# Splitting the next expert's weights into high and low parts on the Scalar and Vector engines instead of GpSimd

A Trainium2 kernel in raw Bass, reviewed for correctness before it was run.

## The reference

~~~python
import numpy as np
import jax
import jax.numpy as jnp
def _softmax(x, axis=-1):
    return jax.nn.softmax(x, axis=axis)
def _gelu(x):
    return jax.nn.gelu(x, approximate=True)
def _silu(x):
    return jax.nn.silu(x)
def _sigmoid(x):
    return jax.nn.sigmoid(x)
def _layernorm(x, axis=-1, eps=1e-05):
    m = jnp.mean(x, axis=axis, keepdims=True)
    v = jnp.var(x, axis=axis, keepdims=True)
    return (x - m) / jnp.sqrt(v + eps)
def _scatter_add(tgt, idx, src, axis=0):
    return tgt.at[idx].add(src)
def _segment_sum(src, seg, n):
    return jax.ops.segment_sum(src, seg, n)
kernel_name = 'mk_seq_preln_d1_jaxref_r4_21166e'
def setup_inputs(seed: int=0):
    np.random.seed(seed)
    _w = jnp.asarray
    def _L0_attn_setup():
        import jax, jax.numpy as jnp
        import numpy as np
        N_EMBED = 512
        N_HEAD = 16
        HEAD_DIM = N_EMBED // N_HEAD
        BATCH, SEQ = (2, 512)
        def _rotate_half(t):
            d = t.shape[-1] // 2
            x1, x2 = (t[..., :d], t[..., d:])
            return jnp.concatenate([-x2, x1], axis=-1)
        key = jax.random.key(seed)
        k1, k2, k3 = jax.random.split(key, 3)
        x = jax.random.normal(k1, (BATCH, SEQ, N_EMBED), dtype=jnp.float32)
        w_attn = jax.random.normal(k2, (N_EMBED, (N_HEAD + 2) * HEAD_DIM), dtype=jnp.float32) * N_EMBED ** (-0.5)
        w_out = jax.random.normal(k3, (N_EMBED, N_EMBED), dtype=jnp.float32) * N_EMBED ** (-0.5)
        return {'x': x, 'w_attn': w_attn, 'w_out': w_out}
    _L0_attn_in = _L0_attn_setup()
    def _L0_ffn_setup():
        import jax, jax.numpy as jnp
        import numpy as np
        SEQ, BS, D, F, E = (256, 2, 512, 512, 8)
        key = jax.random.key(seed)
        ks = jax.random.split(key, 8)
        s = 0.02
        return {'hidden_states': jax.random.normal(ks[0], (SEQ, BS, D), jnp.float32), 'router_w': jax.random.normal(ks[1], (D, E), jnp.float32) * s, 'gate_w': jax.random.normal(ks[2], (E, D, F), jnp.float32) * s, 'up_w': jax.random.normal(ks[3], (E, D, F), jnp.float32) * s, 'down_w': jax.random.normal(ks[4], (E, F, D), jnp.float32) * s, 'shared_gate_w': jax.random.normal(ks[5], (D, F), jnp.float32) * s, 'shared_up_w': jax.random.normal(ks[6], (D, F), jnp.float32) * s, 'shared_down_w': jax.random.normal(ks[7], (F, D), jnp.float32) * s}
    _L0_ffn_in = _L0_ffn_setup()
    _d = {'L0_attn_x': _L0_attn_in['x'], 'L0_attn_w_attn': _L0_attn_in['w_attn'], 'L0_attn_w_out': _L0_attn_in['w_out'], 'L0_ffn_router_w': _L0_ffn_in['router_w'], 'L0_ffn_gate_w': _L0_ffn_in['gate_w'], 'L0_ffn_up_w': _L0_ffn_in['up_w'], 'L0_ffn_down_w': _L0_ffn_in['down_w'], 'L0_ffn_shared_gate_w': _L0_ffn_in['shared_gate_w'], 'L0_ffn_shared_up_w': _L0_ffn_in['shared_up_w'], 'L0_ffn_shared_down_w': _L0_ffn_in['shared_down_w']}
    _x0 = _d['L0_attn_x']
    _d['L0_attn_x'] = jax.random.normal(jax.random.fold_in(jax.random.key(seed), 1), (8, 512, 512), dtype=_x0.dtype)
    del _x0
    return _d
def reference(L0_attn_x, L0_attn_w_attn, L0_attn_w_out, L0_ffn_router_w, L0_ffn_gate_w, L0_ffn_up_w, L0_ffn_down_w, L0_ffn_shared_gate_w, L0_ffn_shared_up_w, L0_ffn_shared_down_w):
    def _L0_attn_ref(x, w_attn, w_out):
        import jax, jax.numpy as jnp
        import numpy as np
        N_EMBED = 512
        N_HEAD = 16
        HEAD_DIM = N_EMBED // N_HEAD
        BATCH, SEQ = (2, 512)
        def _rotate_half(t):
            d = t.shape[-1] // 2
            x1, x2 = (t[..., :d], t[..., d:])
            return jnp.concatenate([-x2, x1], axis=-1)
        B, T, E = x.shape
        H, hd = (N_HEAD, HEAD_DIM)
        qkv = x @ w_attn
        q = qkv[..., :H * hd].reshape(B, T, H, hd).transpose(0, 2, 1, 3)
        k = qkv[..., H * hd:(H + 1) * hd].reshape(B, T, 1, hd).transpose(0, 2, 1, 3)
        v = qkv[..., (H + 1) * hd:].reshape(B, T, 1, hd).transpose(0, 2, 1, 3)
        pos = 10000.0 ** ((-2.0 * jnp.arange(0, hd, 2, dtype=jnp.float32) - 1.0) / hd)
        angles = jnp.arange(T, dtype=jnp.float32)[:, None] * pos[None, :]
        rot = jnp.concatenate([angles, angles], axis=-1)
        cos, sin = (jnp.cos(rot), jnp.sin(rot))
        q = q * cos + _rotate_half(q) * sin
        k = k * cos + _rotate_half(k) * sin
        scores = jnp.matmul(q, jnp.swapaxes(k, -1, -2)) * hd ** (-0.5)
        attn = jax.nn.softmax(scores, axis=-1)
        out = jnp.matmul(attn, v)
        out = out.transpose(0, 2, 1, 3).reshape(B, T, E)
        return out @ w_out
    def _L0_ffn_ref(hidden_states, router_w, gate_w, up_w, down_w, shared_gate_w, shared_up_w, shared_down_w):
        import jax, jax.numpy as jnp
        import numpy as np
        SEQ, BS, D, F, E = (256, 2, 512, 512, 8)
        S, B, Dm = hidden_states.shape
        x = hidden_states.reshape(-1, Dm)
        logits = x @ router_w
        expert_idx = jnp.argmax(logits, axis=-1)
        score = jax.nn.sigmoid(jnp.max(logits, axis=-1))
        xs = x * score[:, None]
        n_experts = router_w.shape[1]
        out = jnp.zeros_like(x)
        for e in range(n_experts):
            m = (expert_idx == e)[:, None]
            xe = jnp.where(m, xs, 0.0)
            h = jax.nn.silu(xe @ gate_w[e]) * (xe @ up_w[e])
            out = out + jnp.where(m, h @ down_w[e], 0.0)
        shared = jax.nn.silu(x @ shared_gate_w) * (x @ shared_up_w) @ shared_down_w
        return (out + shared).reshape(S, B, Dm)
    x = L0_attn_x
    x = x + _L0_attn_ref(_layernorm(x, axis=-1), L0_attn_w_attn, L0_attn_w_out)
    x = x + _L0_ffn_ref(_layernorm(x, axis=-1), L0_ffn_router_w, L0_ffn_gate_w, L0_ffn_up_w, L0_ffn_down_w, L0_ffn_shared_gate_w, L0_ffn_shared_up_w, L0_ffn_shared_down_w)
    return x
_drawn_inputs = setup_inputs
def setup_inputs(seed=0):
    import zlib
    import numpy as np
    out = dict(_drawn_inputs(seed))
    spreads = {}
    factors = {'L0_ffn_router_w': 2.862,
     'L0_ffn_gate_w': 2.704,
     'L0_ffn_up_w': 2.676,
     'L0_ffn_down_w': 2.676}
    for name, (base, spread) in spreads.items():
        noise = np.random.default_rng([zlib.crc32(name.encode()), seed]).standard_normal(out[name].shape)
        drawn = base * np.exp(spread * noise) if base else spread * noise
        out[name] = jnp.asarray(drawn.astype(out[name].dtype))
    for name, factor in factors.items():
        out[name] = (out[name] * factor).astype(out[name].dtype)
    return out
~~~

## The kernel before

This version passed the check below.

Parts that the change does not touch are left out, as marked.

~~~python
import concourse.bass as bass
from concourse import mybir
from contextlib import ExitStack
F32 = mybir.dt.float32
F32R = mybir.dt.float32r
BF16 = mybir.dt.bfloat16
I32 = mybir.dt.int32
U32 = mybir.dt.uint32
ALU = mybir.AluOpType
ACT = mybir.ActivationFunctionType
AX = mybir.AxisListType
P = 128
B, T, D = 8, 512, 512
H, HD = 16, 32
KC = D // P
TT = T // P
GH = P // HD
G = H // GH
NQ = 1 + G
QKV = NQ * P
SCALE = HD ** -0.5
EPS = 1e-5
SROWS = 3 * HD + 1
HALF_SWAP = [(i + HD // 2) % HD for i in range(HD)]
def static_zero(b):
    return isinstance(b, int) and b == 0
class Counter:
    def __init__(self, sem, per):
        self.sem, self.per = sem, per
    def wait(self, eng, b, k):
        v = b * self.per + k
        if not isinstance(v, int) or v > 0:
            eng.wait_ge(self.sem, v)
RING = 3
C_FIRST = 2
USES = {"C": range(C_FIRST, C_FIRST + TT), "T": range(H * KC)}
PER_BANK = {s: [sum(u % RING == k for u in r) for k in range(RING)] for s, r in USES.items()}
A_USES = KC + NQ
C_TILE = 2 * GH
C_STEP = 2
def ring_bank(stage, u):
    return USES[stage][u] % RING
def ring_count(stage, b, u, bank=None):
# ... lines 44 to 47 left out
    return b * (PER_BANK["T"][k] + PER_BANK["C"][k]) + here
def ring_wait(eng, sems, stage, b, u):
    eng.wait_ge(sems[ring_bank(stage, u)], ring_count(stage, b, u))
def ring_take(eng, free, stage, b, u):
    n = ring_count(stage, b, u) - 1
    if not isinstance(n, int) or n > 0:
        eng.wait_ge(free[ring_bank(stage, u)], n)
def ring_wait_all(eng, sems, stage, b, u):
    for k in range(RING):
        eng.wait_ge(sems[k], ring_count(stage, b, u, k))
def terms(pairs):
    two = [(a, c) for (a, _), (c, _) in pairs] + [(l, c) for (_, l), (c, _) in pairs] + \
# ... lines 60 to 65 left out
def attention(nc, x, w_attn, w_out, rope, q_dram, x1):
    with ExitStack() as ctx:
        def sb(name, shape, dt=F32):
            return ctx.enter_context(nc.sbuf_tensor(name, shape, dt))
        def sem(name):
            return ctx.enter_context(nc.semaphore(name))
# ... lines 72 to 102 left out
        ps_s = ctx.enter_context(nc.psum_tensor("ps_s", [P, 2, T], F32))
        ps_ring = ctx.enter_context(nc.psum_tensor("ps_ring", [P, RING, 512], F32))
        ps_o = ctx.enter_context(nc.psum_tensor("ps_o", [P, T], F32))
        ps_sum = ctx.enter_context(nc.psum_tensor("ps_sum", [P, T], F32))
        ps_x = ctx.enter_context(nc.psum_tensor("ps_x", [P, 512], F32))
        RAW = (H + 2) * HD
# ... lines 109 to 148 left out
        block = ctx.enter_context(nc.Block())
        def batches(eng, batch):
            batch(0, True, False)
            with eng.Fori(1, B - 1) as b:
                batch(b, False, False)
            batch(B - 1, False, True)
        KV = NQ - 1
        XT_SLOT = 2 * GH
        def projected(s):
            return s - (XT_SLOT + 2)
        def slot_stored(eng, b, p):
            q_out[p % 2].wait(eng, b, 32 * (p // 2))
        @block.sync
        def _(sp):
# ... lines 163 to 220 left out
        def _(pool):
# ... lines 222 to 235 left out
            def add_pairs(b, h):
                slot, j = h % (2 * GH), h % GH
                sum_done.wait(pool, b, h // GH)
                for k in range(2):
                    ring_wait_all(pool, free, "T", b, h * KC + 2 * k + 1)
                    pool.tensor_tensor(psums[:, j, k, :], probs[:, slot, 2 * k, :], probs[:, slot, 2 * k + 1, :],
                                       ALU.add).then_inc(pair_ok.sem, 1)
            def output(b):
                for g in range(G):
                    oT_hi.wait(pool, b, g + 1)
                    pool.tensor_tensor(xT_lo[:, g, :], o_all[:, g, :], xT_hi[:, g, :].bitcast(F32),
                                       ALU.subtract).then_inc(oT_lo.sem, 1)
            def batch(b, first, last):
                if not first:
# ... lines 250 to 265 left out
        def _(act):
            def copy(out, in_, scale=1.0):
                return act.activation(out, in_, ACT.Copy, scale=scale)
            def normalise(b, t):
# ... lines 270 to 275 left out
            act.wait_ge(raw_q_in, 16)
            copy(wq_hi[:, :, 0:D], raw_q[:, :, 0:D]).then_inc(w_hi_ok, 1)
            for r in range(3):
                copy(wq_hi[:, :, D + r * HD:D + (r + 1) * HD], raw_q[:, :, D:D + HD]).then_inc(w_hi_ok, 1)
            copy(wq_hi[:, :, D + 3 * HD:QKV], raw_q[:, :, D + HD:D + 2 * HD]).then_inc(w_hi_ok, 1)
            act.wait_ge(raw_o_in, 16)
            copy(wo_hi[:, :, :], raw_o).then_inc(w_hi_ok, 1)
            def transposed(b, c):
                a_full.wait(act, b, c + 1)
                copy(xT_hi[:, c, :], ps_s[:, c % 2, :]).then_inc(xt_hi.sem, 1)
            def raw(b, p):
                a_full.wait(act, b, KC + p + 1)
                if p == 0:
                    shift_in.wait(act, b, 0)
                swap_ok.wait(act, b, p)
                copy(q_raw[:, :], ps_s[:, (KC + p) % 2, :]).then_inc(raw_ok.sem, 1)
            def high(b, p, first):
                rot_ok.wait(act, b, p + 1)
# ... lines 294 to 297 left out
                if p == KV:
                    copy(k_stack[0:2 * HD, :], q_rot[0:2 * HD, p % 2, :]).then_inc(k_ok.sem, 1)
                    copy(q_hi[2 * HD:3 * HD, p % 2, :], q_rot[2 * HD:3 * HD, p % 2, :]).then_inc(hi_ok.sem, 1)
                else:
                    copy(q_hi[:, p % 2, :], q_rot[:, p % 2, :]).then_inc(hi_ok.sem, 1)
            def output(b, g, last):
                if g == 0 and not last:
                    a_full.wait(act, b + 1, A_USES)
                o_ok.wait(act, b, g + 1)
                copy(xT_hi[:, g, :], o_all[:, g, :]).then_inc(oT_hi.sem, 1)
            def values(b):
                x_full.wait(act, b, 1)
                pv_done.wait(act, b, 0)
                copy(val[:, :, :], ps_x[:, :].rearrange("p (t d) -> p t d", d=P)[:, :, 3 * HD:P]).then_inc(x_free.sem, 1)
            def shifts(b, g):
                x_full.wait(act, b, 1 + g + 1)
                shift_in.wait(act, b, 16 * g)
                copy(neg_max, ps_x[0:GH * TT, 0:P], scale=-1.0).then_inc(x_free.sem, 1)
            def exps(b, h, first, chunks):
                if not (first and h < 2 * GH) and h % GH == 0 and chunks[0] == 0:
# ... lines 318 to 358 left out
        def _(dve):
            def minus(out, a, b):
                return dve.tensor_tensor(out, a, b.bitcast(F32), ALU.subtract)
            def normalise_stats(b):
# ... lines 363 to 369 left out
                ln_stats.wait(dve, b, 2 * TT)
                dve.tensor_scalar(vareps[:, :], mv[:, :, 1], EPS, None, ALU.add).then_inc(ln_stats.sem, 1)
            def normalise_bias(b):
                ln_rstd.wait(dve, b, 1)
# ... lines 374 to 378 left out
            dve.wait_ge(w_hi_ok, 6)
            minus(wq_lo[:, :, 0:D], raw_q[:, :, 0:D], wq_hi[:, :, 0:D]).then_inc(w_lo_ok, 1)
            for r in range(3):
                cols = slice(D + r * HD, D + (r + 1) * HD)
                minus(wq_lo[:, :, cols], raw_q[:, :, D:D + HD], wq_hi[:, :, cols]).then_inc(w_lo_ok, 1)
            minus(wq_lo[:, :, D + 3 * HD:QKV], raw_q[:, :, D + HD:D + 2 * HD],
                  wq_hi[:, :, D + 3 * HD:QKV]).then_inc(w_lo_ok, 1)
            minus(wo_lo[:, :, :], raw_o, wo_hi[:, :, :]).then_inc(w_lo_ok, 1)
            dve.wait_ge(rope_in, 16)
            def transposed(b, c):
                xt_hi.wait(dve, b, c + 1)
                minus(xT_lo[:, c, :], ps_s[:, c % 2, :], xT_hi[:, c, :]).then_inc(a_free.sem, 1)
            def swap(b, p):
                rot_ok.wait(dve, b, p)
# ... lines 393 to 396 left out
            def rotate(b, p):
                a_free.wait(dve, b, KC + p + 1)
                sin_ok.wait(dve, b, p + 1)
                dve.tensor_tensor(q_rot[:, p % 2, :], q_rot[:, p % 2, :], q_swap[:, :],
                                  ALU.add).then_inc(rot_ok.sem, 1)
            def low(b, p):
                hi_ok.wait(dve, b, p + 1)
# ... lines 404 to 406 left out
                else:
                    minus(q_lo[:, p % 2, :], q_rot[:, p % 2, :], q_hi[:, p % 2, :]).then_inc(lo_ok.sem, 1)
            def residual(b, t):
                xr_in[t % 2].wait(dve, b, 16 * (t // 2 + 1))
                ring_wait(dve, full, "C", b, t)
                dve.tensor_tensor(xres[:, t % 2, :], ps_ring[:, ring_bank("C", t), :], xres[:, t % 2, :],
                                  ALU.add).then_inc(free[ring_bank("C", t)], 1)
            def due_residual(b, n):
                t, rest = divmod(n - 1 - C_TILE, KC * 3 // C_STEP)
# ... lines 416 to 622 left out
E, F = 8, 512
NT = B * T // P
ET = NT + E
RING4 = 4
REGION = B * T + P
NULL_ROW = E * REGION
SORTED_ROWS = NULL_ROW + P
ROW = 2 * D + 16
MATS = 3
EULER = 2.718281828459045
def experts(nc, x1, w_router, w_gate, w_up, w_down, ws_gate, ws_up, ws_down, rows, out):
    with ExitStack() as ctx:
        def sb(name, shape, dt=F32):
            return ctx.enter_context(nc.sbuf_tensor(name, shape, dt))
        def ps(name, cols=512):
            return ctx.enter_context(nc.psum_tensor(name, [P, 512], F32))
        def sem(name):
            return ctx.enter_context(nc.semaphore(name))
# ... lines 641 to 681 left out
        place_sum = sb("place_sum", [P, 1])
        mark_v = sb("mark_v", [P, 1])
        mark_p = sb("mark_p", [P, RING4 + 2])
        counts = sb("counts", [P, E])
        steps128 = sb("steps128", [P, E, NT])
        over = sb("over", [P, E, NT])
        tiles_of = sb("tiles_of", [P, E])
        tile_end = sb("tile_end", [P, E])
        jump = sb("jump", [P, E])
        tile_no = sb("tile_no", [P, ET, E])
        passed = sb("passed", [P, ET, E])
        weighted_p = sb("weighted_p", [P, ET, E])
        tabf = sb("tabf", [P, 6, ET])
        tab = sb("tab", [P, 5, ET], I32)
        EID, ODD, FIRST, BASE, FETCH, TMP = range(6)
        filler = sb("filler", [P, ROW])
        fill_at = sb("fill_at", [P, E])
        fill_row = sb("fill_row", [P, E], U32)
        lane = sb("lane", [P, 1])
        ps_g, ps_u, ps_xt, ps_ht, ps_y, ps_l, ps_k = (
            ps(f"ps_{n}") for n in ("g", "u", "xt", "ht", "y", "l", "k"))
        raw_in, fetched = sem("raw_in"), sem("fetched")
        wr_in, wr_ok = sem("wr_in"), sem("wr_ok")
        cst, cst_v = sem("cst"), sem("cst_v")
        sh_hi, sh_lo = sem("sh_hi"), sem("sh_lo")
        e_hi, e_lo = sem("e_hi"), sem("e_lo")
        xt_in = [Counter(sem(f"xt_in{k}"), 16) for k in range(RING4)]
        row_io = [Counter(sem(f"row_io{k}"), 16) for k in range(RING4)]
        row_in = [Counter(sem(f"row_in{k}"), 16) for k in range(RING4)]
        y_io = [Counter(sem(f"y_io{k}"), 16) for k in range(RING4)]
        stat_ok = Counter(sem("stat_ok"), 3)
        inv_ok = Counter(sem("inv_ok"), 1)
        xn_ok = Counter(sem("xn_ok"), 1)
        g_full, u_full, x_full, h_full, y_full, l_full, k_full = (
            Counter(sem(f"{n}_full"), 1) for n in ("g", "u", "x", "h", "y", "l", "k"))
        silu_ok, xhi_ok, hhi_ok = (Counter(sem(n), 1) for n in ("silu_ok", "xhi_ok", "hhi_ok"))
        xlo_ok, hlo_ok, hid_ok, y_ok = (Counter(sem(n), 1) for n in ("xlo_ok", "hlo_ok", "hid_ok", "y_ok"))
        route = Counter(sem("route"), 6)
        exp_ok = Counter(sem("exp_ok"), 1)
        score_ok = Counter(sem("score_ok"), 2)
        xs_ok = Counter(sem("xs_ok"), 2)
        placed = Counter(sem("placed"), 5)
        token_ok = Counter(sem("token_ok"), 1)
        carried = Counter(sem("carried"), 1)
        table = sem("table")
        table_ok = sem("table_ok")
        count_ps, fill_io, fill_ok = sem("count_ps"), sem("fill_io"), sem("fill_ok")
        block = ctx.enter_context(nc.Block())
        def tiles(eng, t0, count, step):
            for k in range(RING4):
                step(t0 + k, k, k == 0, False)
            with eng.Fori(t0 // RING4 + 1, (t0 + count) // RING4 - 1) as i:
                for k in range(RING4):
                    step(i * RING4 + k, k, False, False)
            for k in range(RING4):
                step(t0 + count - RING4 + k, k, False, k == RING4 - 1)
        def ring_dma(eng, counters, t, k, done):
            v = (t - k) * (16 // RING4) + 16 * done
            if not isinstance(v, int) or v > 0:
                eng.wait_ge(counters[k].sem, v)
        @block.sync
        def _(sp):
            for m, w in enumerate((ws_gate, ws_up, ws_down)):
                sp.dma_start(raw[:, m, :, :], w.rearrange("(c p) n -> p c n", p=P)).then_inc(raw_in, 16)
            sp.dma_start(wr[:, :, :], w_router.rearrange("(c p) n -> p c n", p=P)).then_inc(wr_in, 16)
            def load_x(t, k, first, last):
                if not isinstance(t, int) or t >= RING4:
                    y_ok.wait(sp, t, 1 - RING4)
                sp.dma_start(xt[:, k, :], x1[bass.ds(t * P, P), :]).then_inc(xt_in[k].sem, 16)
            def load_row(t, k, first, last):
                j = t - NT
                at = sp.value_load(tab[0:1, BASE, bass.ds(j, 1)], min_val=0, max_val=NULL_ROW)
                y_ok.wait(sp, t, 1 - RING4)
                sp.dma_start(row[:, k, :], rows[bass.ds(at, P), :]).then_inc(row_in[k].sem, 16)
            for k in range(RING4):
                load_x(k, k, False, False)
            sp.wait_ge(sh_lo, MATS)
            for m, w in enumerate((w_gate, w_up, w_down)):
                sp.dma_start(raw[:, m, :, :], w[0, :, :].rearrange("(c p) n -> p c n", p=P)).then_inc(raw_in, 16)
            with sp.Fori(1, NT // RING4) as i:
                for k in range(RING4):
                    load_x(i * RING4 + k, k, False, False)
            sp.wait_ge(table_ok, 1)
            for k in range(RING4):
                sp.wait_ge(row_io[k].sem, 16 * (NT // RING4))
            sp.wait_ge(fill_io, 16 * (E + 1))
            tiles(sp, NT, ET, load_row)
        @block.gpsimd
        def _(pool):
# ... lines 771 to 773 left out
            pool.memset(minus_half[:, :], -0.5).then_inc(cst, 1)
            pool.memset(euler[:, :], EULER).then_inc(cst, 1)
            pool.memset(mark_p[:, :], 0.0).then_inc(cst, 1)
            pool.memset(filler[:, :], 0.0).then_inc(cst, 1)
            pool.wait_ge(cst, 7)
# ... lines 779 to 802 left out
            PIECE = MATS * KC * F // (NT // RING4)
# ... lines 804 to 806 left out
            def piece(i):
                cols = bass.ds(i * PIECE, PIECE)
                pool.tensor_copy(hi_flat[:, cols], raw_flat[:, cols]).then_inc(e_hi, 1)
                pool.wait_ge(e_hi, i + 1)
                pool.tensor_tensor(lo_flat[:, cols], raw_flat[:, cols], hi_flat[:, cols].bitcast(F32),
                                   ALU.subtract).then_inc(e_lo, 1)
            def shared_step(t, k, first, last):
                route.wait(pool, t, 6)
                pool.tensor_tensor(exp_minus[:, :], euler[:, :], minus_top[:, :], ALU.pow).then_inc(exp_ok.sem, 1)
                if k == 2:
                    if isinstance(t, int) and t < RING4:
                        pool.wait_ge(raw_in, 16 * 2 * MATS)
                    piece((t - 2) // RING4 if isinstance(t, int) else it[0])
                if not last and not (isinstance(t, int) and t + 2 >= NT):
# ... lines 821 to 823 left out
            def scatter(t, k):
# ... lines 825 to 827 left out
                carried.wait(pool, t, 1 - RING4)
                pool.tensor_tensor(mark_p[:, k:k + 1], euler[:, :], euler[:, :], ALU.add).then_inc(carried.sem, 1)
                pool.indirect_dma_start(out=rows, out_offset=bass.IndirectOffsetOnAxis(ap=target[:, k:k + 1], axis=0),
                                        in_=row[:, k, :], in_offset=None).then_inc(row_io[k].sem, 16)
            norm_power(0, 0)
            norm_power(1, 1)
            it = [None]
            for k in range(RING4):
                shared_step(k, k, k == 0, False)
            with pool.Fori(1, NT // RING4 - 1) as i:
                it[0] = i
                for k in range(RING4):
                    shared_step(i * RING4 + k, k, False, False)
            for k in range(RING4):
                shared_step(NT - RING4 + k, k, False, k == RING4 - 1)
            scatter(NT - 1, RING4 - 1)
            pool.wait_ge(e_lo, NT // RING4)
            for m, w in enumerate((w_gate, w_up, w_down)):
                pool.dma_start(raw[:, m, :, :], w[1, :, :].rearrange("(c p) n -> p c n", p=P)).then_inc(fetched, 16)
            pool.wait_ge(fill_ok, 1)
            for k in range(RING4):
                pool.wait_ge(row_io[k].sem, 16 * (NT // RING4))
            for e in range(E):
                pool.indirect_dma_start(out=rows, out_offset=bass.IndirectOffsetOnAxis(ap=fill_row[:, e:e + 1], axis=0),
                                        in_=filler[:, :], in_offset=None).then_inc(fill_io, 16)
            pool.dma_start(rows[NULL_ROW:NULL_ROW + P, :], filler[:, :]).then_inc(fill_io, 16)
            pool.wait_ge(table_ok, 1)
            def expert_step(t, k, first, last):
                j = t - NT
                new = pool.value_load(tab[0:1, FIRST, bass.ds(j, 1)], min_val=0, max_val=1)
                e = pool.value_load(tab[0:1, EID, bass.ds(j, 1)], min_val=0, max_val=E - 1)
                with pool.If(new > 0):
                    odd = pool.value_load(tab[0:1, ODD, bass.ds(j, 1)], min_val=0, max_val=1)
                    pool.wait_ge(y_full.sem, t)
                    pool.wait_ge(fetched, (e + 1) * 16 * MATS)
                    for m in range(MATS):
                        hi = w_hi[:, bass.ds(1 - odd, 1), m, :, :].rearrange("p o c f -> p (o c f)")
                        lo = w_lo[:, bass.ds(1 - odd, 1), m, :, :].rearrange("p o c f -> p (o c f)")
                        src = raw[:, m, :, :].rearrange("p c f -> p (c f)")
                        if m == 0:
                            pool.tensor_tensor(mark_p[:, RING4:RING4 + 1], euler[:, :], euler[:, :], ALU.add)
                        pool.tensor_copy(hi, src).then_inc(e_hi, 1)
                        pool.wait_ge(e_hi, NT // RING4 + e * MATS + m + 1)
                        pool.tensor_tensor(lo, src, hi.bitcast(F32), ALU.subtract).then_inc(e_lo, 1)
                    pool.wait_ge(e_lo, NT // RING4 + (e + 1) * MATS)
                    pool.tensor_tensor(mark_p[:, RING4 + 1:], euler[:, :], euler[:, :], ALU.add)
                    nxt = pool.value_load(tab[0:1, FETCH, bass.ds(j, 1)], min_val=0, max_val=E - 1)
                    for m, w in enumerate((w_gate, w_up, w_down)):
                        pool.dma_start(raw[:, m, :, :], w[bass.ds(nxt, 1), :, :]
                                       .rearrange("o (c p) n -> p (o c) n", p=P)).then_inc(fetched, 16)
                if not first:
                    deliver(t - 1, (k - 1) % RING4)
            def deliver(t, k):
                y_ok.wait(pool, t, 1)
                carried.wait(pool, t, 1 - RING4)
                pool.tensor_tensor(mark_p[:, k:k + 1], euler[:, :], euler[:, :], ALU.add).then_inc(carried.sem, 1)
                pool.indirect_dma_start(out=out, out_offset=bass.IndirectOffsetOnAxis(ap=target[:, k:k + 1], axis=0),
                                        in_=y_out[:, k, :], in_offset=None, bounds_check=B * T - 1,
                                        oob_is_err=False).then_inc(y_io[k].sem, 16)
            tiles(pool, NT, ET, expert_step)
            deliver(NT + ET - 1, RING4 - 1)
            for k in range(RING4):
                pool.wait_ge(y_io[k].sem, 16 * (ET // RING4))
            pool.wait_ge(fetched, 16 * MATS * E)
        @block.scalar
        def _(act):
            def copy(out_, in_):
                return act.activation(out_, in_, ACT.Copy)
            for m in range(MATS):
                act.wait_ge(raw_in, 16 * MATS)
                copy(w_hi[:, 1, m, :, :], raw[:, m, :, :]).then_inc(sh_hi, 1)
            act.wait_ge(wr_in, 16)
            copy(wr_hi[:, :, :], wr[:, :, :]).then_inc(wr_ok, 1)
            def high_x(t):
                x_full.wait(act, t, 1)
                copy(x_hi[:, :, :], ps_xt[:, :].rearrange("p (c t) -> p c t", t=P)).then_inc(xhi_ok.sem, 1)
            def high_h(t):
                h_full.wait(act, t, 1)
                y_full.wait(act, t, 0)
                copy(h_hi[:, :, :], ps_ht[:, :].rearrange("p (c t) -> p c t", t=P)).then_inc(hhi_ok.sem, 1)
            def step(t, k, first, last):
                g_full.wait(act, t, 1)
                hid_ok.wait(act, t, 0)
                act.activation(silu[:, :], ps_g[:, :], ACT.Silu).then_inc(silu_ok.sem, 1)
                if not first:
                    high_h(t - 1)
                if not last:
                    high_x(t + 1)
            for t0, n in ((0, NT), (NT, ET)):
                high_x(t0)
                tiles(act, t0, n, step)
                high_h(t0 + n - 1)
        @block.vector
        def _(dve):
            def minus(o, a, b):
                return dve.tensor_tensor(o, a, b.bitcast(F32), ALU.subtract)
            dve.memset(chosen_so_far[:, :], 0.0).then_inc(cst_v, 1)
            def stats_of(t, k):
                ring_dma(dve, xt_in, t, k, 1)
                dve.bn_stats(st[:, k, :], xt[:, k, :]).then_inc(stat_ok.sem, 1)
                stat_ok.wait(dve, t, 1)
                dve.memset(mark_v[:, :], 0.0)
                dve.bn_aggr(mean_var[:, k, :], st[:, k, :]).then_inc(stat_ok.sem, 1)
                stat_ok.wait(dve, t, 2)
                dve.tensor_scalar(var_eps[:, k:k + 1], mean_var[:, k, 1:2], EPS, None, ALU.add) \
                    .then_inc(stat_ok.sem, 1)
            def normalise(t, k):
                inv_ok.wait(dve, t, 1)
                dve.tensor_scalar(xn[:, k, :], xt[:, k, :], mean_var[:, k, 0:1], inv_std[:, k:k + 1],
                                  ALU.subtract, ALU.mult).then_inc(xn_ok.sem, 1)
            def low_x(t):
                xhi_ok.wait(dve, t, 1)
                minus(x_lo[:, :, :], ps_xt[:, :].rearrange("p (c t) -> p c t", t=P),
                      x_hi[:, :, :]).then_inc(xlo_ok.sem, 1)
            def low_h(t):
                hhi_ok.wait(dve, t, 1)
                minus(h_lo[:, :, :], ps_ht[:, :].rearrange("p (c t) -> p c t", t=P),
                      h_hi[:, :, :]).then_inc(hlo_ok.sem, 1)
            def hidden(t):
# ... lines 947 to 965 left out
            def scale(t, k):
                exp_ok.wait(dve, t, 1)
                dve.tensor_scalar(denom[:, :], exp_minus[:, :], 1.0, None, ALU.add).then_inc(score_ok.sem, 1)
                score_ok.wait(dve, t, 1)
                dve.reciprocal(score[:, :], denom[:, :]).then_inc(score_ok.sem, 1)
# ... lines 971 to 975 left out
                dve.tensor_scalar(row[:, k, 2 * D:ROW], filler[:, 2 * D:ROW], 0.0, token[:, 0:1],
                                  ALU.mult, ALU.add).then_inc(xs_ok.sem, 1)
            def put(t, k):
                k_full.wait(dve, t, 1)
                dve.tensor_tensor(place[:, :], ps_k[:, 0:E], region[:, :], ALU.add).then_inc(placed.sem, 1)
                placed.wait(dve, t, 1)
                dve.tensor_tensor(place1[:, :], place[:, :], chosen[:, :], ALU.mult).then_inc(placed.sem, 1)
                placed.wait(dve, t, 2)
                dve.tensor_reduce(place_sum[:, :], place1[:, :], AX.X, ALU.add).then_inc(placed.sem, 1)
                placed.wait(dve, t, 3)
                ring_dma(dve, row_io, t, k, 0)
                dve.tensor_copy(target[:, k:k + 1], place_sum[:, :]).then_inc(placed.sem, 1)
                dve.tensor_tensor(chosen_so_far[:, :], chosen_so_far[:, :], chosen[:, :],
                                  ALU.add).then_inc(placed.sem, 1)
            def shared_out(t, k):
                y_full.wait(dve, t, 1)
                dve.tensor_tensor(row[:, k, D:2 * D], ps_y[:, :], xt[:, k, :], ALU.add).then_inc(y_ok.sem, 1)
                xs_ok.wait(dve, t, 2)
                dve.tensor_scalar(token[:, :], token[:, :], float(P), None, ALU.add).then_inc(token_ok.sem, 1)
            def shared_step(t, k, first, last):
                if not first:
# ... lines 997 to 1011 left out
            for m in range(MATS):
                dve.wait_ge(sh_hi, m + 1)
                minus(w_lo[:, 1, m, :, :], raw[:, m, :, :], w_hi[:, 1, m, :, :]).then_inc(sh_lo, 1)
            dve.wait_ge(wr_ok, 1)
            minus(wr_lo[:, :, :], wr[:, :, :], wr_hi[:, :, :]).then_inc(wr_ok, 1)
            dve.wait_ge(cst, 16)
            normalise(0, 0)
# ... lines 1019 to 1040 left out
            for e in range(1, E):
                link(dve.tensor_tensor(tile_end[:, e:e + 1], tile_end[:, e - 1:e], tile_end[:, e:e + 1], ALU.add))
            link(dve.tensor_tensor(passed[:, :, :], tile_no[:, :, :],
                                   tile_end[:, :].rearrange("p (o e) -> p o e", o=1).to_broadcast([P, ET, E]),
                                   ALU.is_ge))
            link(dve.tensor_tensor(weighted_p[:, :, :], passed[:, :, :],
                                   jump[:, :].rearrange("p (o e) -> p o e", o=1).to_broadcast([P, ET, E]),
                                   ALU.mult))
            link(dve.tensor_reduce(tabf[:, EID, :], passed[:, :, 0:E - 1], AX.X, ALU.add))
            link(dve.tensor_reduce(tabf[:, BASE, :], weighted_p[:, :, :], AX.X, ALU.add))
            link(dve.scalar_tensor_tensor(tabf[:, BASE, :], tile_no[:, :, 0], float(P), tabf[:, BASE, :],
                                          ALU.mult, ALU.add))
            link(dve.tensor_scalar(tabf[:, BASE, :], tabf[:, BASE, :], float(NULL_ROW), None, ALU.min))
            link(dve.tensor_reduce(tabf[:, TMP, :], passed[:, :, 1:E - 1:2], AX.X, ALU.add))
            link(dve.scalar_tensor_tensor(tabf[:, ODD, :], tabf[:, TMP, :], -2.0, tabf[:, EID, :],
                                          ALU.mult, ALU.add))
            link(dve.memset(tabf[:, FIRST, 0:1], 1.0))
            link(dve.tensor_tensor(tabf[:, FIRST, 1:ET], tabf[:, EID, 1:ET], tabf[:, EID, 0:ET - 1], ALU.subtract))
            link(dve.tensor_scalar(tabf[:, TMP, :], tabf[:, EID, :], float(E - 1), None, ALU.is_lt))
            link(dve.tensor_tensor(tabf[:, FIRST, :], tabf[:, FIRST, :], tabf[:, TMP, :], ALU.mult))
            link(dve.tensor_scalar(tabf[:, FETCH, :], tabf[:, EID, :], 2.0, float(E - 1), ALU.add, ALU.min))
            dve.tensor_copy(tab[:, :, :], tabf[:, 0:5, :]).then_inc(table_ok, 1)
            def expert_out(t, k):
                y_full.wait(dve, t, 1)
                ring_dma(dve, y_io, t - NT, k, 0)
                dve.tensor_copy(target[:, k:k + 1], row[:, k, 2 * D:2 * D + 1])
                dve.tensor_tensor(y_out[:, k, :], ps_y[:, :], row[:, k, D:2 * D], ALU.add).then_inc(y_ok.sem, 1)
            def expert_step(t, k, first, last):
                if not first:
                    low_h(t - 1)
                hidden(t)
                if not last:
                    low_x(t + 1)
                if not first:
                    expert_out(t - 1, (k - 1) % RING4)
            low_x(NT)
            tiles(dve, NT, ET, expert_step)
            low_h(NT + ET - 1)
            expert_out(NT + ET - 1, RING4 - 1)
        @block.tensor
        def _(pe):
            pe.wait_ge(cst, 16)
            pe.wait_ge(cst_v, 1)
            def weights(m, c, s):
                if isinstance(s, int):
                    return w_hi[:, s, m, c, :], w_lo[:, s, m, c, :]
                at = bass.ds(s, 1)
                return (w_hi[:, at, m, c, :].rearrange("p o f -> p (o f)"),
                        w_lo[:, at, m, c, :].rearrange("p o f -> p (o f)"))
            def transpose_x(t, k):
                xlo_ok.wait(pe, t, 0)
                if shared[0]:
                    xn_ok.wait(pe, t, 1)
                    src = xn
                else:
                    ring_dma(pe, row_in, t - NT, k, 1)
                    src = row
                for c in range(KC):
                    last = pe.transpose(ps_xt[:, c * P:(c + 1) * P], src[:, k, c * P:(c + 1) * P], identity[:, :])
                last.then_inc(x_full.sem, 1)
            def gate(t, s):
# ... lines 1102 to 1115 left out
            def down(t, s):
                hlo_ok.wait(pe, t, 1)
                y_ok.wait(pe, t, 0)
                products(pe, ps_y[:, :], [((h_hi[:, c, :], h_lo[:, c, :]), weights(2, c, s))
                                          for c in range(KC)]).then_inc(y_full.sem, 1)
            def router(t):
                route.wait(pe, t, -5)
# ... lines 1123 to 1135 left out
                up(t, 1)
                router(t)
                if not last:
                    transpose_x(t + 1, (k + 1) % RING4)
                if not first:
                    down(t - 1, 1)
            shared = [True]
            pe.wait_ge(sh_lo, MATS)
            pe.wait_ge(wr_ok, 2)
            transpose_x(0, 0)
            tiles(pe, 0, NT, shared_step)
            ranks(NT - 1)
            transpose_h(NT - 1)
            down(NT - 1, 1)
            placed.wait(pe, NT, 0)
            pe.matmul(ps_k[:, 0:E], all_ones[:, :], chosen_so_far[:, :], start=True, stop=True).then_inc(count_ps, 1)
            pe.wait_ge(table_ok, 1)
            def expert_step(t, k, first, last):
                j = t - NT
                e = pe.value_load(tab[0:1, EID, bass.ds(j, 1)], min_val=0, max_val=E - 1)
                s = pe.value_load(tab[0:1, ODD, bass.ds(j, 1)], min_val=0, max_val=1)
                pe.wait_ge(e_lo, NT // RING4 + e * MATS)
                gate(t, s)
                if not first:
                    transpose_h(t - 1)
                up(t, s)
                if not last:
                    transpose_x(t + 1, (k + 1) % RING4)
                if not first:
                    s0 = pe.value_load(tab[0:1, ODD, bass.ds(j - 1, 1)], min_val=0, max_val=1)
                    down(t - 1, s0)
            shared[0] = False
            transpose_x(NT, 0)
            tiles(pe, NT, ET, expert_step)
            transpose_h(NT + ET - 1)
            s = pe.value_load(tab[0:1, ODD, ET - 1:ET], min_val=0, max_val=1)
            down(NT + ET - 1, s)
_INS = ['L0_attn_x', 'L0_attn_w_attn', 'L0_attn_w_out', 'L0_ffn_router_w', 'L0_ffn_gate_w', 'L0_ffn_up_w',
        'L0_ffn_down_w', 'L0_ffn_shared_gate_w', 'L0_ffn_shared_up_w', 'L0_ffn_shared_down_w']
def kernel(**inputs):
    import numpy as _np
    import concourse.bacc as _bacc
    from concourse.bass_utils import run_bass_kernel_spmd as _run
    nc = _bacc.Bacc("TRN2", target_bir_lowering=False, num_devices=1)
    arrays, args = {}, []
    for name in _INS:
        a = _np.ascontiguousarray(inputs[name])
        arrays[f"in_{name}_dram"] = a
        args.append(nc.dram_tensor(f"in_{name}_dram", a.shape, mybir.dt.from_np(a.dtype), kind="ExternalInput").ap())
    arrays["rope"] = rope_table()
    rope = nc.dram_tensor("rope", arrays["rope"].shape, F32, kind="ExternalInput").ap()
    q_dram = nc.dram_tensor("q_dram", (B, G, 2, P, T), F32, kind="Internal").ap()
    x1 = nc.dram_tensor("x1_dram", (B * T, D), F32, kind="Internal").ap()
    rows = nc.dram_tensor("rows_dram", (SORTED_ROWS, ROW), F32, kind="Internal").ap()
    out = nc.dram_tensor("out_0_dram", (B * T, D), F32, kind="ExternalOutput").ap()
# ... lines 1191 to 1196 left out
~~~

## The change

In the expert phase, GpSimd rounded each next expert's raw weights into `w_hi` and computed the remainder into `w_lo`, both slow streaming work on that engine. The change gives the rounding to the Scalar engine and the subtraction to the Vector engine, at the end of their step for the first tile of each expert. New semaphores `n_hi` and `n_lo` link the two halves, release the weights to the Tensor engine, and tell GpSimd when `raw` may be refilled. GpSimd keeps the fetches, the deliveries and the split of expert 0 during the shared phase.

~~~diff
--- before.py
+++ after.py
@@ -1,7 +1,7 @@
 import concourse.bass as bass
 from concourse import mybir
-from contextlib import ExitStack
+from contextlib import ExitStack, contextmanager
 F32 = mybir.dt.float32
 F32R = mybir.dt.float32r
 BF16 = mybir.dt.bfloat16
 I32 = mybir.dt.int32
@@ -704,8 +704,10 @@
         wr_in, wr_ok = sem("wr_in"), sem("wr_ok")
         cst, cst_v = sem("cst"), sem("cst_v")
         sh_hi, sh_lo = sem("sh_hi"), sem("sh_lo")
         e_hi, e_lo = sem("e_hi"), sem("e_lo")
+        n_hi = sem("n_hi")
+        n_lo = sem("n_lo")
         xt_in = [Counter(sem(f"xt_in{k}"), 16) for k in range(RING4)]
         row_io = [Counter(sem(f"row_io{k}"), 16) for k in range(RING4)]
         row_in = [Counter(sem(f"row_in{k}"), 16) for k in range(RING4)]
         y_io = [Counter(sem(f"y_io{k}"), 16) for k in range(RING4)]
@@ -734,8 +736,18 @@
                 for k in range(RING4):
                     step(i * RING4 + k, k, False, False)
             for k in range(RING4):
                 step(t0 + count - RING4 + k, k, False, k == RING4 - 1)
+        @contextmanager
+        def next_weights(eng, t):
+            j = t - NT
+            new = eng.value_load(tab[0:1, FIRST, bass.ds(j, 1)], min_val=0, max_val=1)
+            with eng.If(new > 0):
+                e = eng.value_load(tab[0:1, EID, bass.ds(j, 1)], min_val=0, max_val=E - 1)
+                odd = eng.value_load(tab[0:1, ODD, bass.ds(j, 1)], min_val=0, max_val=1)
+                yield (e, lambda m: w_hi[:, bass.ds(1 - odd, 1), m, :, :].rearrange("p o c f -> p (o c f)"),
+                       lambda m: w_lo[:, bass.ds(1 - odd, 1), m, :, :].rearrange("p o c f -> p (o c f)"),
+                       lambda m: raw[:, m, :, :].rearrange("p c f -> p (c f)"))
         def ring_dma(eng, counters, t, k, done):
             v = (t - k) * (16 // RING4) + 16 * done
             if not isinstance(v, int) or v > 0:
                 eng.wait_ge(counters[k].sem, v)
@@ -856,21 +868,9 @@
                 j = t - NT
                 new = pool.value_load(tab[0:1, FIRST, bass.ds(j, 1)], min_val=0, max_val=1)
                 e = pool.value_load(tab[0:1, EID, bass.ds(j, 1)], min_val=0, max_val=E - 1)
                 with pool.If(new > 0):
-                    odd = pool.value_load(tab[0:1, ODD, bass.ds(j, 1)], min_val=0, max_val=1)
-                    pool.wait_ge(y_full.sem, t)
-                    pool.wait_ge(fetched, (e + 1) * 16 * MATS)
-                    for m in range(MATS):
-                        hi = w_hi[:, bass.ds(1 - odd, 1), m, :, :].rearrange("p o c f -> p (o c f)")
-                        lo = w_lo[:, bass.ds(1 - odd, 1), m, :, :].rearrange("p o c f -> p (o c f)")
-                        src = raw[:, m, :, :].rearrange("p c f -> p (c f)")
-                        if m == 0:
-                            pool.tensor_tensor(mark_p[:, RING4:RING4 + 1], euler[:, :], euler[:, :], ALU.add)
-                        pool.tensor_copy(hi, src).then_inc(e_hi, 1)
-                        pool.wait_ge(e_hi, NT // RING4 + e * MATS + m + 1)
-                        pool.tensor_tensor(lo, src, hi.bitcast(F32), ALU.subtract).then_inc(e_lo, 1)
-                    pool.wait_ge(e_lo, NT // RING4 + (e + 1) * MATS)
+                    pool.wait_ge(n_lo, 1 + (e + 1) * MATS)
                     pool.tensor_tensor(mark_p[:, RING4 + 1:], euler[:, :], euler[:, :], ALU.add)
                     nxt = pool.value_load(tab[0:1, FETCH, bass.ds(j, 1)], min_val=0, max_val=E - 1)
                     for m, w in enumerate((w_gate, w_up, w_down)):
                         pool.dma_start(raw[:, m, :, :], w[bass.ds(nxt, 1), :, :]
@@ -912,12 +912,22 @@
                 if not first:
                     high_h(t - 1)
                 if not last:
                     high_x(t + 1)
-            for t0, n in ((0, NT), (NT, ET)):
-                high_x(t0)
-                tiles(act, t0, n, step)
-                high_h(t0 + n - 1)
+            def expert_step(t, k, first, last):
+                step(t, k, first, last)
+                with next_weights(act, t) as (e, hi, lo, src):
+                    act.wait_ge(y_full.sem, t)
+                    act.wait_ge(fetched, (e + 1) * 16 * MATS)
+                    for m in range(MATS):
+                        copy(hi(m), src(m)).then_inc(n_hi, 1)
+            high_x(0)
+            tiles(act, 0, NT, step)
+            high_h(NT - 1)
+            high_x(NT)
+            act.wait_ge(table_ok, 1)
+            tiles(act, NT, ET, expert_step)
+            high_h(NT + ET - 1)
         @block.vector
         def _(dve):
             def minus(o, a, b):
                 return dve.tensor_tensor(o, a, b.bitcast(F32), ALU.subtract)
@@ -1072,8 +1082,15 @@
                 if not last:
                     low_x(t + 1)
                 if not first:
                     expert_out(t - 1, (k - 1) % RING4)
+                with next_weights(dve, t) as (e, hi, lo, src):
+                    for m in range(MATS):
+                        dve.wait_ge(n_hi, e * MATS + m + 1)
+                        dve.memset(mark_v[:, :], 0.0)
+                        minus(lo(m), src(m), hi(m)).then_inc(n_lo, 1)
+            dve.memset(mark_v[:, :], 0.0).then_inc(n_lo, 1)
+            dve.wait_ge(table_ok, 1)
             low_x(NT)
             tiles(dve, NT, ET, expert_step)
             low_h(NT + ET - 1)
             expert_out(NT + ET - 1, RING4 - 1)
@@ -1153,9 +1170,9 @@
             def expert_step(t, k, first, last):
                 j = t - NT
                 e = pe.value_load(tab[0:1, EID, bass.ds(j, 1)], min_val=0, max_val=E - 1)
                 s = pe.value_load(tab[0:1, ODD, bass.ds(j, 1)], min_val=0, max_val=1)
-                pe.wait_ge(e_lo, NT // RING4 + e * MATS)
+                pe.wait_ge(n_lo, 1 + e * MATS)
                 gate(t, s)
                 if not first:
                     transpose_h(t - 1)
                 up(t, s)
@@ -1164,8 +1181,9 @@
                 if not first:
                     s0 = pe.value_load(tab[0:1, ODD, bass.ds(j - 1, 1)], min_val=0, max_val=1)
                     down(t - 1, s0)
             shared[0] = False
+            pe.wait_ge(e_lo, NT // RING4)
             transpose_x(NT, 0)
             tiles(pe, NT, ET, expert_step)
             transpose_h(NT + ET - 1)
             s = pe.value_load(tab[0:1, ODD, ET - 1:ET], min_val=0, max_val=1)
~~~

## The check

The check is the build for the chip, then a run in the instruction-level simulator with its race detector on. The run must end, and the outputs must be finite and agree with the reference within bounds. The ways it can end:

A. it passes
B. a data race: two accesses to the same memory (SBUF, PSUM or DRAM) that nothing orders, a PSUM bank conflict among them
C. a semaphore race: a wait that different increments can meet, or an increment or clear that is not ordered with a wait and can change what the wait sees
D. deadlock or hang: instructions wait on each other for ever, whether the build finds the cycle, the simulator stops, or the run times out
E. NaN or inf turns up in an output or on the way
F. wrong values: finite, but they differ from the reference by more than the check allows
G. a read of memory that was never written or still holds another tile's data, or an access out of bounds
H. the build refuses the kernel: no space, an operand or instruction that the hardware rules do not allow, or a check of the builder such as low-precision accumulation
I. the chip stops the program with an error

## The review, before the run

**Counts.** FIRST is set for experts 0 to 6. ACT therefore raises `n_hi` 7·3 = 21 times, and DVE's largest wait is 6·3+2+1 = 21. `n_lo` gets 1 from the memset before the loop plus 21, so 22. PE's largest wait `1 + e * MATS` is 22, and GpSimd's `1 + (e + 1) * MATS` peaks at 22. `fetched` still reaches 48 + 7·48 = 384, which is the final wait. Each new semaphore has one incrementing engine, in program order.

**Deadlock.** At tile t, ACT runs `step` first, so `high_h(t-1)` and `high_x(t+1)` are issued before it waits `y_full >= t`. PE's `down(t-1)` needs `high_h(t-1)` and DVE's `low_h(t-1)`, which precedes DVE's wait on `n_hi`. GpSimd waits for `n_lo` from the same tile, and nothing before that increment needs a later delivery. An expert of one tile also works. No cycle found.

**w_hi and w_lo slots.** ACT waits `y_full` before writing slot `1 - odd`, so the previous expert's last `down` is finished. DVE inherits that through `n_hi`. PE reads after `n_lo`, which follows `n_hi`. Expert 0's slot is covered by the new `pe.wait_ge(e_lo, NT // RING4)`. Safe.

**raw.** ACT waits `fetched`, DVE waits `n_hi`, and GpSimd overwrites only after all three `n_lo` increments. Safe.

**tab.** ACT and DVE both wait `table_ok` before their first `value_load`. Safe.

**Shapes and numerics.** The same `[P, 2048]` views were used on GpSimd. ACT copy and DVE `minus` already split the shared weights this way. A dynamic output on ACT is new, and ACT has no spacer between its register-valued waits and the copy. That leaves a small build risk.

**Scratch marks, the least trusted place.** DVE now does this for each m:

`dve.wait_ge(n_hi, e * MATS + m + 1)`
`dve.memset(mark_v[:, :], 0.0)`
`minus(lo(m), src(m), hi(m)).then_inc(n_lo, 1)`

The three memsets write the same `[P, 1]` column. Between memset m=0 and memset m=1, DVE waits only on `n_hi`. ACT produces that in a straight run of copies and never waits for `n_lo`. No completed DVE increment returns to DVE between the two writes, so only program order separates them.

The earlier use in `stats_of` did not have this gap. There the memset is followed by `bn_aggr(...).then_inc(stat_ok.sem, 1)` and `stat_ok.wait(dve, t, 2)`.

The rest of the kernel treats program order on DVE or GpSimd as insufficient. `shared_out` waits `xs_ok` before DVE overwrites `token`, which DVE itself read. `swap` waits `rot_ok` on DVE's own increment. On GpSimd, `carried.wait(pool, t, 1 - RING4)` appears to exist only to order rewrites of `mark_p[:, k]`. The Trainium skill's "VectorE: DVE Perf Modes" says the pipeline drain is not a data-visibility fence between DVE operations. Its measured failure is a read after a write, not a write after a write, but a detector working from semaphore order can still report a write after a write.

GpSimd's `mark_p[:, RING4 + 1:]` lost its cover too. Formerly the next expert's `e_hi` waits proved the previous mark complete. Now, for an expert of four tiles (at most 512 tokens, certain to occur somewhere near the mean of 512), the last `carried` wait before the next mark is in `deliver(t+2)`. It asks for t−1 and so covers only marks before tile t's step. Ordering then rests on a DMA that GpSimd issued after the mark. That same route already existed for `mark_p[:, k]`, yet `carried` was added there.

The written values are constants, so wrong outputs are unlikely. The exposure is the race detector.

Chances: A 35%, B 47%, C 4%, D 4%, E 1%, F 2%, G 1%, H 5%, I 1%.

Forecast: B

## The result

The version failed with a data race.

~~~text
RaceCondition: Single-core race (core 0)
WRITE(mark_v) without proper synchronization with prior op WRITE(mark_v) which is DVE instruction #1831, but this WRITE is only synchronized with DVE instructions through #1828.
Prior Instruction I-8080 : DVE Memset wait:S[n_hi]>=R[DVE_tmp_8077] out=[dt.float32@mark_v_set:[[1, 128], [1, 1]]] mode=Const constant=0 
Current Instruction I-8097 : DVE Memset wait:S[n_hi]>=R[DVE_tmp_8094] out=[dt.float32@mark_v_set:[[1, 128], [1, 1]]] mode=Const constant=0 
~~~

## The repair

A later version passed the same check. Against the failing version:

~~~diff
--- before.py
+++ after.py
@@ -675,19 +675,20 @@
         score = sb("score", [P, 1])
         rank_of = sb("rank_of", [P, E])
         winner = sb("winner", [P, 1])
         chosen = sb("chosen", [P, E], BF16)
         chosen_so_far = sb("chosen_so_far", [P, E], BF16)
         place = sb("place", [P, E])
         place1 = sb("place1", [P, E])
         place_sum = sb("place_sum", [P, 1])
         mark_v = sb("mark_v", [P, 1])
-        mark_p = sb("mark_p", [P, RING4 + 2])
+        mark_w = sb("mark_w", [P, MATS])
+        mark_p = sb("mark_p", [P, RING4 + 1])
         counts = sb("counts", [P, E])
         steps128 = sb("steps128", [P, E, NT])
         over = sb("over", [P, E, NT])
         tiles_of = sb("tiles_of", [P, E])
         tile_end = sb("tile_end", [P, E])
         jump = sb("jump", [P, E])
         tile_no = sb("tile_no", [P, ET, E])
         passed = sb("passed", [P, ET, E])
         weighted_p = sb("weighted_p", [P, ET, E])
@@ -699,18 +700,19 @@
         fill_row = sb("fill_row", [P, E], U32)
         lane = sb("lane", [P, 1])
         ps_g, ps_u, ps_xt, ps_ht, ps_y, ps_l, ps_k = (
             ps(f"ps_{n}") for n in ("g", "u", "xt", "ht", "y", "l", "k"))
         raw_in, fetched = sem("raw_in"), sem("fetched")
         wr_in, wr_ok = sem("wr_in"), sem("wr_ok")
         cst, cst_v = sem("cst"), sem("cst_v")
         sh_hi, sh_lo = sem("sh_hi"), sem("sh_lo")
         e_hi, e_lo = sem("e_hi"), sem("e_lo")
+        marked = sem("marked")
         n_hi = sem("n_hi")
         n_lo = sem("n_lo")
         xt_in = [Counter(sem(f"xt_in{k}"), 16) for k in range(RING4)]
         row_io = [Counter(sem(f"row_io{k}"), 16) for k in range(RING4)]
         row_in = [Counter(sem(f"row_in{k}"), 16) for k in range(RING4)]
         y_io = [Counter(sem(f"y_io{k}"), 16) for k in range(RING4)]
         stat_ok = Counter(sem("stat_ok"), 3)
         inv_ok = Counter(sem("inv_ok"), 1)
         xn_ok = Counter(sem("xn_ok"), 1)
@@ -858,25 +860,27 @@
                 pool.dma_start(raw[:, m, :, :], w[1, :, :].rearrange("(c p) n -> p c n", p=P)).then_inc(fetched, 16)
             pool.wait_ge(fill_ok, 1)
             for k in range(RING4):
                 pool.wait_ge(row_io[k].sem, 16 * (NT // RING4))
             for e in range(E):
                 pool.indirect_dma_start(out=rows, out_offset=bass.IndirectOffsetOnAxis(ap=fill_row[:, e:e + 1], axis=0),
                                         in_=filler[:, :], in_offset=None).then_inc(fill_io, 16)
             pool.dma_start(rows[NULL_ROW:NULL_ROW + P, :], filler[:, :]).then_inc(fill_io, 16)
             pool.wait_ge(table_ok, 1)
+            pool.tensor_tensor(mark_p[:, RING4:], euler[:, :], euler[:, :], ALU.add).then_inc(marked, 1)
             def expert_step(t, k, first, last):
                 j = t - NT
                 new = pool.value_load(tab[0:1, FIRST, bass.ds(j, 1)], min_val=0, max_val=1)
                 e = pool.value_load(tab[0:1, EID, bass.ds(j, 1)], min_val=0, max_val=E - 1)
                 with pool.If(new > 0):
+                    pool.wait_ge(marked, 1 + e)
                     pool.wait_ge(n_lo, 1 + (e + 1) * MATS)
-                    pool.tensor_tensor(mark_p[:, RING4 + 1:], euler[:, :], euler[:, :], ALU.add)
+                    pool.tensor_tensor(mark_p[:, RING4:], euler[:, :], euler[:, :], ALU.add).then_inc(marked, 1)
                     nxt = pool.value_load(tab[0:1, FETCH, bass.ds(j, 1)], min_val=0, max_val=E - 1)
                     for m, w in enumerate((w_gate, w_up, w_down)):
                         pool.dma_start(raw[:, m, :, :], w[bass.ds(nxt, 1), :, :]
                                        .rearrange("o (c p) n -> p (o c) n", p=P)).then_inc(fetched, 16)
                 if not first:
                     deliver(t - 1, (k - 1) % RING4)
             def deliver(t, k):
                 y_ok.wait(pool, t, 1)
                 carried.wait(pool, t, 1 - RING4)
@@ -1080,19 +1084,19 @@
                     low_h(t - 1)
                 hidden(t)
                 if not last:
                     low_x(t + 1)
                 if not first:
                     expert_out(t - 1, (k - 1) % RING4)
                 with next_weights(dve, t) as (e, hi, lo, src):
                     for m in range(MATS):
                         dve.wait_ge(n_hi, e * MATS + m + 1)
-                        dve.memset(mark_v[:, :], 0.0)
+                        dve.memset(mark_w[:, m:m + 1], 0.0)
                         minus(lo(m), src(m), hi(m)).then_inc(n_lo, 1)
             dve.memset(mark_v[:, :], 0.0).then_inc(n_lo, 1)
             dve.wait_ge(table_ok, 1)
             low_x(NT)
             tiles(dve, NT, ET, expert_step)
             low_h(NT + ET - 1)
             expert_out(NT + ET - 1, RING4 - 1)
         @block.tensor
         def _(pe):
~~~

## Which parts matter

Each of these was run through the same check:

- only the part of the repair at lines 684 to 684 (from `mark_p = sb("mark_p", [P, RING4 + 2])`) of the failing version: was refused by the build ("AssertionError: tensor_tensor free size mismatch: AP[0] has 0 elements per partition, AP[1] has 1 elements per partition /   line 782, in experts: @block.gpsimd /   line 888, in _: tiles(pool, NT, ET, expert_step)")
- only the part of the repair at lines 708 to 708 (from `n_hi = sem("n_hi")`) of the failing version: failed with a data race, as before
- the repair without its part at lines 867 to 867 (from `def expert_step(t, k, first, last):`) of the failing version: deadlocked ("DeadlockException: Deadlock detected! / simulate(): machine quiescent with 6 timeline(s) still parked — deadlock: /   core 0 I-11139: parked on SemWait { wait: SyncWait { sync_type: semaphore, id: 193, ant_name: Some("hlo_ok"), wait_mode: sem_ge_reg, wait_value: None, wait_reg: Some("PE_tmp_10817") }, receive_overhead_ns: 12 }")
- the repair without its part at lines 872 to 873 (from `pool.wait_ge(n_lo, 1 + (e + 1) * MATS)`) of the failing version: was refused by the build ("AssertionError: tensor_tensor free size mismatch: AP[0] has 0 elements per partition, AP[1] has 1 elements per partition /   line 783, in experts: @block.gpsimd /   line 890, in _: tiles(pool, NT, ET, expert_step)")
- the repair without its part at lines 1089 to 1089 (from `dve.memset(mark_v[:, :], 0.0)`) of the failing version: failed with a data race, as before

## Why

The fault is one scratch column that the Vector engine writes three times for each of experts 0 to 6 with nothing between the writes that proves the earlier one complete:

`dve.wait_ge(n_hi, e * MATS + m + 1)`
`dve.memset(mark_v[:, :], 0.0)`
`minus(lo(m), src(m), hi(m)).then_inc(n_lo, 1)`

For e = 0 the three waits ask `n_hi` for 1, 2 and 3. Those values come from the Scalar engine's loop `copy(hi(m), src(m)).then_inc(n_hi, 1)`. The waits beside it, on `y_full` and `fetched`, stand before the loop, and no wait stands between the copies. All three increments can therefore occur before the Vector engine has finished its first memset. A wait on `n_hi` tells the Vector engine about Vector work that the Scalar engine's waits up to there had proved complete, and nothing about its own memset of the previous m. `n_lo` does carry that news, but in this loop the Vector engine only raises it.

The message fits this. Both instructions are Memsets of `mark_v`, and each carries an `n_hi` wait. The earlier one is DVE #1831, while the later one is synchronized only through #1828. Which expert or which m they belong to is not counted out here.

The lines of the repair that remove the fault are `mark_w = sb("mark_w", [P, MATS])` and `dve.memset(mark_w[:, m:m + 1], 0.0)`. Each m gets its own column, so no column is written twice for one expert. The run of the repair without its line 1089 still fails with a data race, as before, and that decides it.

The next expert writes the same columns again, but that rewrite is ordered:
- In its step for the next expert's first tile t, PE waits `pe.wait_ge(n_lo, 1 + e * MATS)`, which takes in all three earlier subtractions.
- PE then issues `down(t - 1)`, which brings `y_full` to t.
- The Scalar engine waits for that value before it raises `n_hi`.

The repair therefore removes the conflict. It does not hide it. The values written were constant zeros throughout.

The `marked` lines order GpSimd's own marks. There are 1 + 7 = 8 increments, and the largest wait is 1 + 6 = 7. They have no part in the reported race: the run without line 1089 had all of them and still failed. Adding the semaphore alone (line 708) also changed nothing.

The other part runs show only that the pieces depend on each other:
- With `mark_p` cut to five columns, the old slice `mark_p[:, RING4 + 1:]` is empty, so the build refuses it.
- Without the increment before `expert_step`, GpSimd's wait for `marked` at 1 (e = 0) stands ahead of the only increments left, which follow it in the same `If` body. GpSimd waits on itself. PE's reported wait on `hlo_ok` fits a later consequence.

Not settled: whether GpSimd's mark would have been reported next, and whether `mark_w` alone passes with `mark_p` left at `RING4 + 2` columns (not run). A Vector wait on its own `n_lo`, at least `1 + e * MATS + m`, before each memset would copy the pattern in `stats_of`; that too is not run.

## On a chip

Harm on a chip is unlikely: both writes put 0.0 into the same column, and no shown line reads `mark_v`, so either order leaves the same bytes. This rests on the code. The Trainium skill's "VectorE: DVE Perf Modes" measures stale reads after writes on this engine and reports no measurement of a write after a write.

## The review in hindsight

The review was right in letter and in place. The deciding step was: "ACT produces that in a straight run of copies and never waits for `n_lo`. No completed DVE increment returns to DVE between the two writes". It asked what each wait proves about the engine's own earlier work and compared that with `stats_of`, where such proof exists.

Two points were weaker. For the GpSimd mark it called an expert of at most four tiles "certain to occur". The mean of 512 does guarantee one among the eight experts. But marks are made only at the first tiles of experts 0 to 6, so only experts 0 to 5 lie between two marks, and the small one may be 6 or 7. No run isolates that mark.

The build doubt about the Scalar engine's missing spacer did not come true: the failing version built, and the repair left that code as it was and passed.

## What to carry to other kernels

When work moves from one engine to a pair joined by semaphores, check the scratch and marker writes as well as the data: a constant that is never read still counts as a write to the race detector. For each location an engine other than PE writes twice, find a wait or an explicit drain that proves its own first write complete. A wait on another engine's counter does so only if that engine, directly or through another engine's wait, waited for the first write before raising it. Where no such wait or drain exists, add one, or, for a mark that nothing reads, give each write its own column and check that the next trip's rewrite is ordered.
